# A change to a kernel

A Trainium2 kernel in raw Bass. Each change is traced through the code before it is run; then its result is given, and at the end why.

## The inputs

From the reference program:

~~~python
kernel_name = 'mk_flamingo_gated_d2_seqx_r4_3c956f'
~~~

The reference program's inputs, by name, type and shape:

~~~text
x: float32 [4, 512, 512]
ctx_1024: float32 [4, 512, 256]
g_xattn: float32 [2]
g_ffn: float32 [2]
L0_xattn_in_proj_w: float32 [512, 256]
L0_xattn_conv_w: float32 [512, 4]
L0_xattn_conv_b: float32 [512]
L0_xattn_x_proj_w: float32 [48, 512]
L0_xattn_dt_proj_w: float32 [512, 16]
L0_xattn_dt_proj_b: float32 [512]
L0_xattn_A_log: float32 [512, 16]
L0_xattn_D: float32 [512]
L0_ffn_gate_w: float32 [2048, 512]
L0_ffn_gate_b: float32 [2048]
L0_ffn_val_w: float32 [2048, 512]
L0_ffn_val_b: float32 [2048]
L0_ffn_out_w: float32 [512, 2048]
L0_ffn_out_b: float32 [512]
L1_xattn_Wq: float32 [512, 2048]
L1_xattn_Wk: float32 [256, 2048]
L1_xattn_Wv: float32 [256, 2048]
L1_xattn_Wo: float32 [2048, 512]
L1_xattn_gq: float32 [128]
L1_xattn_gk: float32 [128]
L1_ffn_gate_up_proj: float32 [4, 512, 1024]
L1_ffn_down_proj: float32 [4, 512, 512]
~~~

## The kernel

This version passes the check below. Parts that the changes do not touch are left out, as marked.

~~~python
import concourse.bass as bass
from concourse import mybir
from contextlib import ExitStack
F32 = mybir.dt.float32
BF16 = mybir.dt.bfloat16
FP8 = mybir.dt.float8e4
ALU = mybir.AluOpType
ACT = mybir.ActivationFunctionType
AXX = mybir.AxisListType.X
NB, L, DX, DC = 4, 512, 512, 256
NS = 16
HID = 2048
NH, HD = 16, 128
GH = 4
NJ = NB * NH
NE, IE = 4, 512
MAGIC = 12582912.0
EPS = 1e-5
NKS = 3
NWO = 4
NW = 3
UW = 27744
SEMS = """
p_set c_act c_dve q_abs q_sum q_mm q_thr q_cut q_rnd q_put q_raw q_part q_row
m_ip m_xp m_dt m_s m_yt m_xs m_u m_xd m_re m_ex m_ln m_da m_z m_ac m_w m_h0 m_c m_hn m_g m_x m_rv m_rs
f_t f_g f_v f_ht f_o f_x f_th f_hc f_rv f_rs f_hn f_q f_z f_sc f_ob f_pad f_p f_h f_hq f_y
x_rv x_rs x_hn x_t x_c
k_k k_v k_n k_kc k_sq k_vc k_nv k_p k_t k_tc
a_s a_q a_nq a_pt a_o a_w a_mx a_m a_nqv a_nqs a_nt a_rc a_x a_qs a_e a_ptc a_oc a_rq a_pd a_tr
e_xt e_g e_u e_d e_xc e_s e_rv e_rs e_hn e_it e_y
# ... lines 31 to 37 left out
    def __init__(self, sem):
        self.sem, self.n = sem, 0
    def up(self):
        self.n += 1
        return self.sem, 1
    def now(self):
        return self.sem, self.n
QUANT = []
for w in range(3):
    QUANT += [("abs", w, c) for c in range(4)] + [("put", w, c) for c in range(4)]
    if w == 1:
        QUANT += [("bias", 0, k) for k in range(3)]
MAMBA = [("conv", t) for t in range(4)] + [("silu", 0), ("xp", 0), ("dt", 0), ("exp", 0), ("one", 0)]
# ... lines 51 to 54 left out
    def entry(t):
        return [("e", t, 0), ("e", t, 1), ("o", t, 0), ("e", t, 2)]
# ... lines 57 to 68 left out
FFN = ffn_order()
XT = [("st", t) for t in range(4)] + [("hn", t) for t in range(4)] + [("xt", t) for t in range(4)]
LBANK = {}
# ... lines 72 to 76 left out
    for kind, t, k in FFN:
# ... lines 78 to 88 left out
KV = []
# ... lines 90 to 94 left out
KBANK = {}
# ... lines 96 to 99 left out
ATTN = [x for j in range(2) for x in [("q", j, k) for k in range(4)] + [("nq", j, 0), ("nt", j, 0)][:2 - 2 * j]]
# ... lines 101 to 121 left out
def on_pe(j):
    return j < J0 or j >= J1
ABANK = {}
# ... lines 125 to 130 left out
def expert_cols(ex):
    return [(cs, m) for cs in ((slice(0, 384), slice(384, 512)) if ex == 0 else (slice(0, 512),)) for m in range(4)]
EXP = [("ln", 0, 0)] + [("turn", 0, b) for b in range(3)] + [("gu", 0, i) for i in range(4)] + [("dn", 0, b) for b in range(3)]
# ... lines 134 to 136 left out
ENGINES = ("PE", "DVE", "ACT", "POOL", "SP", "DMA", "SUM")
def mamba(b):
    out = []
    def part(name, does, *needs):
        bank = [LBANK[x] for x in [(b, *name)] if x in LBANK]
        out.append(("M", does, [(b, *n) if isinstance(n[0], str) else n for n in needs], (b, *name), bank, bank))
    for kind, i in MAMBA:
        if kind == "conv":
            part((kind, i), [("PE", 1.75), ("ACT", 0.6), ("DVE", 2.9)], *([(b - 1, "yt", 3)] if b else []))
        elif kind in ("silu", "xp", "dt", "exp", "one"):
# ... lines 147 to 155 left out
        elif kind == "scan":
            part((kind, i), [("DVE", 2.45 if i else 4.5), ("ACT", 1.4)], ("scan", i - 1) if i else ("init", 0))
        elif kind == "out":
            part((kind, i), [("DVE", 1.3), ("POOL", 0.8), ("SUM", 5.0)])
        elif kind == "ln":
            part((kind, i), [("DVE", 1.0), ("POOL", 1.0)], *([(NB, "w", 4 * b - 5, 3)] if b > 1 else []))
        elif kind == "hn":
# ... lines 163 to 170 left out
    def part(name, does, *needs, take=(), free=()):
        out.append(("F", does, [(b, *n) if isinstance(n[0], str) else n for n in needs], (b, *name), [LBANK[(b, *x)] for x in take], [LBANK[(b, *x)] for x in free]))
    for kind, t, k in FFN:
# ... lines 174 to 198 left out
    for kind, t in XT:
# ... lines 200 to 206 left out
def weights():
    out = []
    for kind, w, c in QUANT:
        if kind == "abs":
            out.append(("Q", [("DMA", 5.0 if w else (17.0, 4.0, 9.0, 5.0)[c]), ("ACT", 2.0)], [(0, "put", w - 1, c)] if w else [], (0, kind, w, c), [], []))
        elif kind == "put":
            out.append(("Q", ([] if c else [("DMA", 8.0), ("DVE", 0.2), ("PE", 0.2), ("DVE", 0.9)]) + [("POOL", 8.0), ("ACT", 2.0)], [(0, "abs", w, 3)], (0, kind, w, c), [], []))
        else:
            out.append(("Q", [("ACT", 1.1), ("DVE", 2.4)] if c < 2 else [("DVE", 1.2)], [(0, "bias", 0, c - 1) if c else (0, "put", 1, 0)], (0, kind, w, c), [], []))
    return out
def keys():
    out, at = [], {x: n for n, x in enumerate(KV)}
    for n, x in enumerate(KV):
        b, q, kind, i = x
        bank = KBANK.get(x)
        does = {"k": [("PE", 1.75), ("ACT", 1.2)], "v": [("PE", 1.75), ("ACT", 0.6)], "n": [("PE", 3.7)], "nv": [("ACT", 0.25), ("POOL", 3.0)],
                "r": [("PE", 0.2), ("ACT", 0.3)] + ([("DMA", 8.0)] if q == 3 else [])}[kind]
        needs = {"nv": [("K", at.get((b, q, "n", 0)))], "n": [("K", at.get((b, q, "k", 3)))], "r": [("K", at.get((b, q, "nv", 0)))]}.get(kind, [])
        take = [] if kind == "nv" else [bank]
        out.append(("K", does, needs, ("K", n), take, [KBANK[b, q, "n", 0]] if kind == "nv" else [] if kind == "n" else take))
    return out
def context():
    out = []
    for kind, j, k in ATTN:
        does = {"q": [("PE", 0.86)] + ([("ACT", 1.3)] if k == 3 else []), "nq": [("PE", 0.35), ("ACT", 0.4)], "nt": [("PE", 0.2), ("ACT", 0.3), ("POOL", 1.1)], "s": [("PE", 0.86), ("DVE", 0.9)], "ex": [("ACT", 0.95)],
                "rc": [("POOL", 1.03 if k else 1.2)], "tr": [("DVE", 0.65)], "mv": [("DMA", 2.5)], "mr": [("DMA", 4.0)], "t": [("PE", 0.56), ("ACT", 0.6)], "mix": [("PE", 3.45), ("ACT", 0.6)], "w": [("PE", 3.45), ("DVE", 0.8)]}[kind]
        needs = {"q": [(j // NH, "xxt", 3)] + ([] if j else [("K", KV.index((NB - 1, 3, "n", 0)))]), "nq": [(NB, "q", j, 3)], "nt": [(NB, "nq", j, 0)], "s": [(NB, "nt", j, 0)] + ([] if j else [("K", len(KV) - 1)]) + ([(NB, "t" if on_pe(j - 2) else "tr", j - 2, 3)] if j > 1 else []), "ex": [(NB, "s", j, 3)], "rc": [(NB, "rc", j, k - 1) if k else (NB, "ex", j, 3)],
                 "t": [(NB, "rc", j, k + 1)] + ([(NB, "mix", j - 1 if j < J0 else J1 - 3, 0)] if j else []), "mix": [(NB, "t", j, 3) if on_pe(j) else (NB, "mr", j, 0)], "tr": [(NB, "rc", j, k + 1)] + ([(NB, "mv", j - 1, 0)] if j > J0 else []),
                 "mv": [(NB, "tr", j, 3)], "mr": [(NB, "mv", j, 0), (NB, "mix", max(j - 3, J0 - 1), 0)], "w": [(NB, "mix", GH * j + GH - 1, 0)]}[kind]
        bank = [ABANK[x] for x in [(kind, j, k)] if x in ABANK]
        out.append(("A", does, needs, (NB, kind, j, k), bank if kind != "q" or k == 0 else [], bank if kind != "q" or k == 3 else []))
    return out
def experts():
    out = []
    for kind, ex, p in EXP:
# ... lines 242 to 247 left out
        if ex or kind in ("next", "dn") or kind == "gu" and p >= 4:
# ... lines 249 to 253 left out
FIRST = {"PE": "MFAQKE", "DVE": "AFMQKE", "ACT": "AFMQKE", "POOL": "MAFQKE", "DMA": "QMAFKE", "SUM": "MAFQKE"}
# ... lines 255 to 263 left out
    def tell(s, e, i):
        order[e] += [s] * (i + 1 - told[s, e])
        told[s, e] = max(told[s, e], i + 1)
# ... lines 267 to 288 left out
        (t, _), s, e, i, k = best
        _, does, _, name, take, gives = streams[s][i]
# ... lines 291 to 310 left out
def flamingo(nc, A, out):
    ctx = ExitStack()
    with ctx:
        def sb(name, shape, dt=F32):
            return ctx.enter_context(nc.sbuf_tensor("s_" + name, shape, dt))
        S = {n: ctx.enter_context(nc.semaphore(n)) for n in SEMS}
        bcd = nc.dram_tensor("bc_scratch", [NB, 2 * NS, L], F32, kind="Internal").ap()
        x3d = nc.dram_tensor("x3_scratch", [NB * L, DX], F32, kind="Internal").ap()
        brd = nc.dram_tensor("bias_scratch", [128, 1024], BF16, kind="Internal").ap()
        kTd = nc.dram_tensor("k_scratch", [NJ, 128, L], F32, kind="Internal").ap()
        Vd = nc.dram_tensor("v_scratch", [NJ, 128, L], F32, kind="Internal").ap()
        ptd = nc.dram_tensor("p_scratch", [J1 - J0, 128, 4 * L], F32, kind="Internal").ap()
        rkd = nc.dram_tensor("rk_scratch", [NJ, L], F32, kind="Internal").ap()
# ... lines 324 to 344 left out
        thr = sb("thr", [128, 3])
# ... lines 346 to 348 left out
        du = sb("du", [128, 4, L])
        M = sb("M", [128, 5120])
        xd = M[0:48, 4200:4712]
        bcs = [sb(f"bc{i}", [128, 2, L]) for i in range(2)]
        st = sb("st", [128, 64])
        krs = sb("krs", [128, 64])
        U = sb("U", [128, UW])
        banks = [ctx.enter_context(nc.psum_tensor(f"p_{i}", [128, 512], F32)) for i in range(8)]
        def rep(ap, n):
            return ap.unsqueeze(1).to_broadcast([ap.shape[0], n, ap.shape[1]])
        def flat(t):
            return t[:, :, :].rearrange("p t l -> p (t l)")
        def two(ap):
            return ap.rearrange("p (t l) -> p t l", t=2)
        stg = [U[:, 0:2048], U[:, 2048:4096], flat(xr[1]), U[:, 7168:9216]]
        junk = U[:, 4096:5120].bitcast(BF16)
        raw = U[:, 5120:6144]
        rows_, part = (U[:, o:o + 512].bitcast(BF16) for o in (6144, 6656))
# ... lines 367 to 373 left out
        dA = [M[:, i * 1024:(i + 1) * 1024] for i in range(2)]
        wy = [M[:, 2048 + i * 1024:3072 + i * 1024] for i in range(NW)]
        def term(b, i):
            n = 2 * NS * b + i
            return n % NW, 16 * (n // NW + 1)
        cT = [U[:, 9216 + 1024 * i:10240 + 1024 * i].rearrange("p (t l) -> p t l", t=2) for i in range(NB)]
        wk, wv = (U[:, o:o + 1024].rearrange("p (k n) -> p k n", k=2) for o in (13312, 14336))
        ks = [U[:, 15360 + 2048 * i:17408 + 2048 * i].rearrange("p (h t) -> p h t", h=4) for i in range(NKS)]
# ... lines 382 to 393 left out
        PT = U[:, 13312:15360].rearrange("p (t n) -> p t n", t=4)
        turned = U[:, 2048:4096]
        blocks = [U[:, 13312:15360], U[:, 0:2048], M[:, 3072:5120]]
        OT = [U[:, 15360 + 512 * i:15872 + 512 * i] for i in range(NWO)]
        wo = [U[:, 17408 + 512 * i:17920 + 512 * i] for i in range(NWO)]
        kT = [U[:, 19456 + 512 * i:19968 + 512 * i] for i in range(2)]
        V = [U[:, 20480 + 512 * i:20992 + 512 * i].rearrange("p (t n) -> p t n", t=4) for i in range(2)]
# ... lines 401 to 405 left out
        aq = U[:, 27648:27744]
        wd = {n: A[n].rearrange("(k p) n -> p k n", p=128) for n in ("Wq", "Wk", "Wv", "Wo")}
        def value(j):
            return (j % 2, j // 2 + 1) if j < J0 else ((j - J0) % 3, (j - J0) // 3 + 1 + (J0 // 2 if (j - J0) % 3 < 2 else 0))
        def turns(j):
            return j + 1 if j < J0 else J0 + 1
        def head_stats(j):
            return [aq[:, 32 + 20 * (j % 3) + 4 * i:36 + 20 * (j % 3) + 4 * i] for i in range(5)]
# ... lines 414 to 422 left out
        def ebank(i):
            return 6 + i % 2 if i < 14 else i % 8
        def load_stage(e, w, c):
            src = A[("gateT", "valT", "outT")[w]].rearrange("(t p) h -> p t h", p=128)
            if w < 2:
                e.dma_start(stg[c], src[:, c, :]).then_inc(S[f"d_st{c}"], 16)
            else:
                e.dma_start(stg[c].rearrange("p (t h) -> p t h", t=4), src[:, 4 * c:4 * c + 4, :]).then_inc(S[f"d_st{c}"], 16)
        def tensor(e):
            freed = {}
            def vacant(bk):
                if bk in freed:
                    e.wait_ge(*freed[bk])
            def pe_quant():
                for kind, w, c in QUANT:
                    if kind == "put" and c == 0:
                        e.wait_ge(S["p_set"], 8)
                        e.wait_ge(S["q_sum"], w + 1)
                        vacant(6)
                        e.matmul(banks[6][:, 0:1], onesf, wab[:, 12 + w:13 + w], start=True, stop=True).then_inc(S["q_mm"], 1)
                        freed[6] = (S["q_thr"], w + 1)
                    yield
            def pe_mamba(b):
                c = bcs[0] if b else cT[0]
                for kind, i in MAMBA:
                    if kind == "conv":
# ... lines 449 to 457 left out
                        e.matmul(banks[bk][:], ipw[:, 0, i * 128:(i + 1) * 128], c[:, 0, :], start=True, stop=False)
                        e.matmul(banks[bk][:], ipw[:, 1, i * 128:(i + 1) * 128], c[:, 1, :], start=False, stop=True).then_inc(S["m_ip"], 1)
                        freed[bk] = (S["m_xs"], 4 * b + i + 1)
                    elif kind == "xp":
# ... lines 462 to 488 left out
            def bias(t, bk, group, o):
                r = slice(32 * group, 32 * group + 9)
                e.matmul(banks[bk][:], xT[t % 2][r, 4, :], brow[r, o:o + 512], start=True, stop=False)
            def product(t, bk, ch, wt):
                for k in range(4):
                    ins = e.matmul(banks[bk][:], xT[t % 2][:, k, :], wt[:, k, ch * 512:(ch + 1) * 512], start=False, stop=(k == 3))
                return ins
# ... lines 496 to 543 left out
            def pe_turn(b):
                for kind, t in XT:
                    if kind == "xt":
                        bk = LBANK[b, "xt", t]
                        vacant(bk)
                        e.wait_ge(S["x_hn"], 4 * b + t + 1)
                        for k in range(4):
                            ins = e.transpose(banks[bk][:, k * 128:(k + 1) * 128], ltmp[t][:, k * 128:(k + 1) * 128], identf[:])
                        ins.then_inc(S["x_t"], 1)
                        freed[bk] = (S["x_c"], 4 * b + t + 1)
                    yield
# ... lines 555 to 654 left out
                def turn(ex, bs):
                    nonlocal i
                    for b in bs:
                        bk = ebank(i)
                        i += 1
                        vacant(bk)
                        e.wait_ge(S["e_hn"], 4 * ex + b + 1)
                        for k in range(4):
                            ins = e.transpose(banks[bk][:, k * 128:(k + 1) * 128], etmp[b][:, k * 128:(k + 1) * 128], identf[:])
                        ins.then_inc(S["e_xt"], 1)
                        freed[bk] = (S["e_xc"], 4 * ex + b + 1)
# ... lines 666 to 705 left out
        def vector(e):
            v = Chain(S["dve_own"])
            def rowstat(src, dst, tmp, rv):
                e.bn_stats(tmp, src).then_inc(*v.up())
                e.wait_ge(*v.now())
                e.bn_aggr(dst, tmp).then_inc(*v.up())
                e.wait_ge(*v.now())
                e.tensor_scalar(dst[:, 1:2], dst[:, 1:2], EPS, None, ALU.add).then_inc(S[rv], 1)
            def constants():
                e.wait_ge(S["c_act"], 2)
                e.tensor_scalar(Aneg, Aneg, -1.0, None, ALU.mult).then_inc(S["c_dve"], 1)
                e.tensor_scalar(obt[:], obt[:], gts[:, 2:3], None, ALU.mult).then_inc(S["c_dve"], 1)
                e.tensor_tensor(gqk[:, 0:1], gqk[:, 0:1], gqk[:, 1:2], ALU.mult).then_inc(S["c_dve"], 1)
                e.wait_ge(S["c_dve"], 3)
                e.tensor_scalar(gqk[:, 0:1], gqk[:, 0:1], HD ** -0.5, None, ALU.mult).then_inc(S["c_dve"], 1)
            def dve_quant():
                for kind, w, c in QUANT:
                    if kind == "put":
                        if c == 0:
                            e.wait_ge(S["q_abs"], 4 * w + 4)
                            e.tensor_reduce(wab[:, 12 + w:13 + w], wab[:, 4 * w:4 * w + 4], AXX, ALU.add).then_inc(S["q_sum"], 1)
                            e.wait_ge(S["q_mm"], w + 1)
                            e.tensor_scalar(gam[:, w:w + 1], banks[6][:, 0:1], 1.0 / (DX * HID), EPS, ALU.mult, ALU.max).then_inc(*v.up())
                            e.wait_ge(*v.now())
                            e.reciprocal(thr[:, w:w + 1], gam[:, w:w + 1]).then_inc(S["q_thr"], 1)
                            e.wait_ge(S["q_thr"], w + 1)
                            if w < 2:
                                e.wait_ge(S["d_raw"], 128)
                                r = raw[:, 512 * w:512 * w + 512]
                                e.tensor_scalar(r, r, thr[:, w:w + 1], None, ALU.mult).then_inc(S["q_raw"], 1)
                    elif kind == "bias":
                        if c < 2:
                            e.wait_ge(S["q_part"], c + 1)
                            if c == 0:
                                e.tensor_scalar(rows_, part, pick[:, 0:1], None, ALU.mult).then_inc(*v.up())
                            else:
                                e.wait_ge(*v.now())
                                e.scalar_tensor_tensor(rows_, part, pick[:, 1:2], rows_, ALU.mult, ALU.add).then_inc(*v.up())
                            e.tensor_tensor(raw, raw, part, ALU.subtract).then_inc(S["q_raw"], 1)
                        else:
                            e.wait_ge(*v.now())
                            e.wait_ge(S["q_raw"], 4)
                            e.scalar_tensor_tensor(rows_, raw, pick[:, 2:3], rows_, ALU.mult, ALU.add).then_inc(S["q_row"], 1)
                    yield
            def dve_mamba(b):
                x = xr[b % 2]
                for kind, i in MAMBA:
                    if kind == "conv":
# ... lines 754 to 757 left out
                        e.wait_ge(*v.now())
                        e.wait_ge(S["m_xs"], 4 * b + i + 1)
                        e.tensor_scalar(ac[:, i, :], xs_[:, i, 0:512], cw[:, i, 0:1], cb[:, i:i + 1], ALU.mult, ALU.add).then_inc(*v.up())
                        for k in range(1, 4):
# ... lines 762 to 766 left out
                        e.tensor_scalar(M1, M0, 1.0, None, ALU.add).then_inc(S["m_w"], 1)
                        if b == 0:
                            constants()
                    elif kind == "soft":
                        ts = slice(i // 4 * 2, i // 4 * 2 + 2)
                        if i == 0:
                            e.wait_ge(S["m_ln"], b + 1)
                            e.wait_ge(S["m_re"], 4 * b + 4)
                        if i % 4 == 0:
                            e.scalar_tensor_tensor(M1[:, ts], M1[:, ts], 1.0, M0[:, ts], ALU.subtract, ALU.subtract).then_inc(*v.up())
                        else:
# ... lines 778 to 780 left out
                            elif i % 4 == 2:
                                e.tensor_tensor(dl[:, ts, :], dl[:, ts, :], du[:, ts, :], ALU.add).then_inc(*v.up())
                            else:
                                ins = e.tensor_tensor(du[:, ts, :], dl[:, ts, :], u[:, ts, :], ALU.mult)
                                ins.then_inc(*v.up())
                                e.memset(two(dA[i // 4])[:, :, 0:1], 0.0).then_inc(S["m_h0"], 1)
                    elif kind == "mul":
                        n, g = divmod(i, 2)
                        if g == 0:
                            e.wait_ge(S[f"d_bc{n % 2}"], 32 * ((NS * b + n) // 2 + 1))
                        if i >= NW:
                            s, count = term(b, i - NW)
                            e.wait_ge(S[f"d_w{s}"], count)
                        e.tensor_tensor(two(wy[term(b, i)[0]]), du[:, 2 * g:2 * g + 2, :], rep(bcs[n % 2][:, 0, :], 2), ALU.mult).then_inc(*v.up())
                    elif kind == "scan":
                        w = wy[term(b, i)[0]]
                        e.wait_ge(*v.now())
                        e.wait_ge(S["m_da"], 64 * b + 2 * i + 2)
                        e.tensor_tensor_scan(w, dA[i % 2], w, 0.0, ALU.mult, ALU.add).then_inc(S["m_s"], 1)
                        if i == 0:
                            e.wait_ge(S["m_h0"], 2 * b + 2)
                            for t in range(4):
                                e.tensor_scalar(u[:, t, :], u[:, t, :], Dv[:, t:t + 1], None, ALU.mult).then_inc(*v.up())
                    elif kind == "out":
                        n, g = divmod(i, 2)
                        w = two(wy[term(b, i)[0]])
                        e.wait_ge(S["m_s"], 32 * b + i + 1)
                        e.tensor_tensor(w, w, rep(bcs[n % 2][:, 1, :], 2), ALU.mult).then_inc(S["m_c"], 1)
                    elif kind == "ln":
                        if i == 0:
                            e.wait_ge(S[f"d_x{b % 2}"], 16 * (b // 2 + 1))
                        rowstat(x[:, i, :], st[:, 8 * i:8 * i + 2], st[:, 8 * i + 2:8 * i + 8], "m_rv")
                    elif kind == "hn":
                        if i == 0:
                            for k in range(2 * NS - NW, 2 * NS):
                                s, count = term(b, k)
                                e.wait_ge(S[f"d_w{s}"], count)
                        e.wait_ge(S["m_rs"], 4 * b + i + 1)
                        e.tensor_scalar(M1[:, i, :], x[:, i, :], st[:, 8 * i:8 * i + 1], st[:, 8 * i + 1:8 * i + 2], ALU.subtract, ALU.mult).then_inc(S["m_hn"], 1)
                    elif kind == "gate":
                        for t in range(4):
                            e.wait_ge(S["m_z"], 4 * b + t + 1)
                            e.tensor_tensor(M0[:, t, :], u[:, t, :], M1[:, t, :], ALU.mult).then_inc(S["m_g"], 1)
                    elif kind == "yt":
                        e.wait_ge(S["m_yt"], 4 * b + i + 1)
                        e.scalar_tensor_tensor(x[:, i, :], banks[LBANK[b, "yt", i]][:], gts[:, 0:1], x[:, i, :], ALU.mult, ALU.add).then_inc(S["m_x"], 1)
                    yield
            def quant_row(src, amax, dst, sc, mul, done):
                e.tensor_scalar(sc[:, 0:1], amax, mul, EPS, ALU.mult, ALU.max).then_inc(*v.up())
                e.wait_ge(*v.now())
                e.reciprocal(sc[:, 1:2], sc[:, 0:1]).then_inc(*v.up())
                e.wait_ge(*v.now())
                e.tensor_scalar(sc[:, 1:2], sc[:, 1:2], 127.0 * mul, None, ALU.mult).then_inc(*v.up())
                e.wait_ge(*v.now())
                e.tensor_scalar(src, src, sc[:, 1:2], MAGIC, ALU.mult, ALU.add).then_inc(*v.up())
                e.wait_ge(*v.now())
                n = src.shape[1] // len(done)
                for i, up in enumerate(done):
                    e.tensor_scalar(dst[:, n * i:n * i + n], src[:, n * i:n * i + n], MAGIC, 127.0, ALU.subtract, ALU.min).then_inc(*up)
            def dve_ffn(b):
                x = xr[b % 2]
                for kind, t, k in FFN:
                    xt, qt, f = x[:, t, :], fq[:, 32 * t:32 * t + 32], 4 * b + t
                    if kind == "e" and k == 0:
                        if t == 0:
                            e.wait_ge(S["m_x"], 4 * b + 4)
                        rowstat(xt, qt[:, 0:2], qt[:, 2:8], "f_rv")
                    elif kind == "e" and k == 1:
                        if t == 0 and b == 0:
                            e.wait_ge(S["q_put"], 12)
                        e.wait_ge(S["f_rs"], f + 1)
                        e.tensor_scalar(xn, xt, qt[:, 0:1], qt[:, 1:2], ALU.subtract, ALU.mult).then_inc(S["f_hn"], 1)
                        e.wait_ge(S["f_hn"], f + 1)
                        e.tensor_reduce(qt[:, 8:9], xn, AXX, ALU.max, apply_absolute_value=True).then_inc(*v.up())
                        e.wait_ge(*v.now())
                        if f:
# ... lines 857 to 862 left out
                        for i in range(3):
# ... lines 864 to 867 left out
                            if i < 2:
                                e.wait_ge(*v.now())
                                e.tensor_tensor(qt[:, 22 + i:23 + i], p, z[:, 0, 3 * i:3 * i + 1], ALU.subtract).then_inc(*v.up())
                                p = qt[:, 22 + i:23 + i]
                        e.tensor_scalar(qt[:, 12:13], qt[:, 10:11], gam[:, 0:1], 0.5 / 127.0, ALU.mult, ALU.mult).then_inc(*v.up())
                        e.tensor_scalar(qt[:, 13:14], qt[:, 10:11], gam[:, 1:2], 2.0 / 127.0, ALU.mult, ALU.mult).then_inc(*v.up())
                        e.wait_ge(*v.now())
                        e.tensor_tensor(qt[:, 13:14], qt[:, 13:14], qt[:, 12:13], ALU.mult).then_inc(S["f_sc"], 1)
                    elif kind == "m" and k % 2 == 1:
# ... lines 877 to 888 left out
                        e.wait_ge(S["f_h"], i + 1)
                        e.tensor_reduce(qt[:, 24 + ch:25 + ch], h[:, ch * 512:(ch + 1) * 512], AXX, ALU.max, apply_absolute_value=True).then_inc(*v.up())
                    elif kind == "l" and k == 0:
                        e.wait_ge(*v.now())
                        e.tensor_reduce(qt[:, 16:17], qt[:, 24:28], AXX, ALU.max).then_inc(*v.up())
                        e.wait_ge(*v.now())
                        if f:
                            e.wait_ge(S["f_ht"], 4 * f)
                        quant_row(h, qt[:, 16:17], hq, qt[:, 18:20], 0.5, [(S["f_hq"], 1)] * 2)
                        e.tensor_scalar(qt[:, 20:21], qt[:, 18:19], gam[:, 2:3], 1.0 / 127.0, ALU.mult, ALU.mult).then_inc(*v.up())
                        e.wait_ge(*v.now())
                        e.tensor_scalar(qt[:, 20:21], qt[:, 20:21], gts[:, 2:3], None, ALU.mult).then_inc(*v.up())
                    elif kind == "l" and k == 4:
                        e.wait_ge(S["f_o"], f + 1)
                        e.wait_ge(S["f_ob"], f + 1)
                        e.wait_ge(*v.now())
                        e.scalar_tensor_tensor(xt, banks[LBANK[b, "o", t]][:], qt[:, 20:21], xt, ALU.mult, ALU.add).then_inc(S["f_y"], 1)
                    yield
            def dve_turn(b):
                x = xr[b % 2]
                for kind, t in XT:
                    if kind == "st":
                        if t == 0:
                            e.wait_ge(S["f_y"], 4 * b + 4)
                        rowstat(x[:, t, :], aq[:, 8 * t:8 * t + 2], aq[:, 8 * t + 2:8 * t + 8], "x_rv")
                    elif kind == "hn":
                        e.wait_ge(S["x_rs"], 4 * b + t + 1)
                        e.tensor_scalar(ltmp[t], x[:, t, :], aq[:, 8 * t:8 * t + 1], aq[:, 8 * t + 1:8 * t + 2], ALU.subtract, ALU.mult).then_inc(S["x_hn"], 1)
                    yield
            def dve_keys():
                for _ in KV:
                    yield
            def dve_attn():
                for kind, j, k in ATTN:
                    mx, nm, sm, rc, rq = head_stats(j)
                    if kind == "s":
# ... lines 925 to 932 left out
                        e.tensor_tensor_reduce(out=Pm[j % 2][:, k, :], in0=banks[ABANK[kind, j, k]][:], in1=rkb[j % 2], scale=rq[:, k:k + 1], scalar=-3.0e38,
                                               op0=ALU.mult, op1=ALU.max, accum_out=mx[:, k:k + 1]).then_inc(S["a_mx"], 1)
                        if k == 3:
                            e.wait_ge(S["a_mx"], 4 * j + 4)
# ... lines 937 to 948 left out
            def dve_experts():
# ... lines 950 to 964 left out
                for kind, ex, p in EXP:
# ... lines 966 to 989 left out
                    else:
# ... lines 991 to 993 left out
                        e.wait_ge(S["e_d"], 4 * ex + p + 1)
                        e.scalar_tensor_tensor(x, banks[bk][:], gts[:, 3:4], x, ALU.mult, ALU.add).then_inc(S["e_y"], 1)
                    yield
            streams = {"Q": dve_quant(), "M": (x for b in range(NB) for x in dve_mamba(b)), "F": (x for b in range(NB) for g in (dve_ffn(b), dve_turn(b)) for x in g),
# ... lines 998 to 1000 left out
        def scalar(e):
            v = Chain(S["act_own"])
            def constants():
                e.wait_ge(S["d_const"], 64)
                e.activation(gts[:], gts[:], ACT.Tanh).then_inc(S["c_act"], 1)
                e.activation(Aneg, Aneg, ACT.Exp).then_inc(S["c_act"], 1)
            def act_quant():
                for kind, w, c in QUANT:
                    if kind == "abs":
                        i = 4 * w + c
                        e.wait_ge(S[f"d_st{c}"], 16 * (w + 1))
                        if i:
                            e.wait_ge(S["q_abs"], i)
                        e.activation(junk, stg[c], ACT.Abs, accum_out=wab[:, i:i + 1]).then_inc(S["q_abs"], 1)
                    elif kind == "put":
                        i = 4 * w + c
                        dst = (wqg, wqv)[w][:, c, :] if w < 2 else wqo[:, 4 * c:4 * c + 4, :].rearrange("p t h -> p (t h)")
                        e.wait_ge(S["q_rnd"], i + 1)
                        e.activation(dst, stg[c], ACT.Copy, bias=-MAGIC, saturate=False).then_inc(S["q_put"], 1)
                        if w < 2:
                            e.wait_ge(S["q_put"], i + 1)
# ... lines 1022 to 1026 left out
            def act_mamba(b):
                def decay(i):
                    n, g = divmod(i, 2)
                    av = two(dA[i % 2])
                    if i >= 2:
                        e.wait_ge(S["m_s"], 32 * b + i - 1)
                    else:
                        e.wait_ge(S["m_h0"], 2 * b + i + 1)
                    for t in range(2):
                        e.activation(av[:, t, 1:512], dl[:, 2 * g + t, 1:512], ACT.Exp, scale=Aneg[:, 2 * g + t, n:n + 1]).then_inc(S["m_da"], 1)
                for kind, i in MAMBA:
                    if kind == "conv":
                        if i == 0 and b:
                            e.wait_ge(S["m_x"], 4 * b)
                        e.wait_ge(S["m_ip"], 4 * b + i + 1)
                        e.copy(xs_[:, i, 3:515], banks[LBANK[b, "conv", i]][:]).then_inc(S["m_xs"], 1)
# ... lines 1043 to 1096 left out
            def act_turn(b):
                for kind, t in XT:
                    if kind == "xt":
                        if t == 0 and b >= 2:
                            e.wait_ge(S["a_q"], NH * (b - 1))
                        e.wait_ge(S["x_t"], 4 * b + t + 1)
                        e.copy(axT[b % 2][:, :, t * 128:(t + 1) * 128], banks[LBANK[b, "xt", t]][:].rearrange("p (k t) -> p k t", k=4)).then_inc(S["x_c"], 1)
                    yield
# ... lines 1105 to 1176 left out
                def turn(ex, bs):
                    nonlocal i
                    for b in bs:
                        bk = ebank(i)
                        i += 1
                        e.wait_ge(S["e_xt"], 4 * ex + b + 1)
                        if ex >= 2 and b == 0:
                            e.wait_ge(S["e_u"], 8 + 4 * (ex - 2))
                        e.copy(exT[ex % 2][:, :, b * 128:(b + 1) * 128], banks[bk][:].rearrange("p (k t) -> p k t", k=4)).then_inc(S["e_xc"], 1)
# ... lines 1186 to 1210 left out
        def gpsimd(e):
            def setup():
                e.memset(ones[:], 1.0).then_inc(S["p_set"], 1)
                e.memset(onesf, 1.0).then_inc(S["p_set"], 1)
                e.memset(mhalf[:], -0.5).then_inc(S["p_set"], 1)
                e.memset(mone[:], -1.0).then_inc(S["p_set"], 1)
                e.memset(identf[:], 0.0).then_inc(S["p_set"], 1)
                e.wait_ge(S["p_set"], 5)
                e.affine_select(out=identf[:], in_=identf[:], compare_op=ALU.not_equal, fill=1.0, base=0,
                                pattern=[[-1, 128]], channel_multiplier=1).then_inc(S["p_set"], 1)
                e.wait_ge(S["p_set"], 6)
                e.tensor_copy(identb[:], identf[:]).then_inc(S["p_set"], 1)
                e.memset(raw, 0.0).then_inc(S["p_set"], 1)
            def power(ap, wait, done):
                e.wait_ge(*wait)
                e.tensor_tensor(ap, ap, mhalf[:, 0:ap.shape[1]], ALU.pow).then_inc(S[done], 1)
            def pool_quant():
                for kind, w, c in QUANT:
                    if kind == "put":
                        i, src = 4 * w + c, stg[c]
                        if c == 0:
                            e.wait_ge(S["q_thr"], w + 1)
                        e.tensor_scalar(src, src, thr[:, w:w + 1], 1.0, ALU.mult, ALU.min).then_inc(S["q_cut"], 1)
                        e.wait_ge(S["q_cut"], i + 1)
                        e.tensor_scalar(src, src, -1.0, MAGIC, ALU.max, ALU.add).then_inc(S["q_rnd"], 1)
                    yield
            def pool_mamba(b):
                for kind, i in MAMBA:
                    if kind == "ln":
                        power(st[:, 8 * i + 1:8 * i + 2], (S["m_rv"], 4 * b + i + 1), "m_rs")
                    elif kind == "out":
                        g, (s, _) = i % 2, term(b, i)
                        e.wait_ge(S["m_c"], 32 * b + i + 1)
                        if i >= 2:
                            last, count = term(b, i - 2)
                            e.wait_ge(S[f"d_w{last}"], count)
                        e.dma_start(u[:, 2 * g:2 * g + 2, :], two(wy[s]), accum_op=ALU.add).then_inc(S[f"d_w{s}"], 16)
                    yield
            def pool_ffn(b):
                x = xr[b % 2]
                for kind, t, k in FFN:
                    f, qt = 4 * b + t, fq[:, 32 * t:32 * t + 32]
                    if kind == "e" and k == 0:
                        if f == 0:
                            e.wait_ge(S["d_rows"], 16)
                            e.memset(xb[:, 512:640], 0.0).then_inc(S["f_pad"], 1)
                        power(qt[:, 1:2], (S["f_rv"], f + 1), "f_rs")
                    elif kind == "o":
                        if f == 0:
                            e.wait_ge(S["c_dve"], 2)
                        e.wait_ge(S["f_hn"], f + 1)
                        e.tensor_tensor(x[:, t, :], x[:, t, :], obt[:], ALU.add).then_inc(S["f_ob"], 1)
                    yield
            def pool_turn(b):
                for kind, t in XT:
                    if kind == "st":
                        power(aq[:, 8 * t + 1:8 * t + 2], (S["x_rv"], 4 * b + t + 1), "x_rs")
                    yield
            def pool_keys():
                for b, q, kind, i in KV:
                    if kind == "nv":
                        power(krs[:, 16 * b:16 * b + 16], (S["k_nv"], NB * q + b + 1), "k_p")
                    yield
            def pool_attn():
                for kind, j, k in ATTN:
# ... lines 1276 to 1283 left out
                    elif kind == "rc":
                        e.wait_ge(S["a_rc"], j + 1)
                        P = Pm[j % 2][:, k - 1, :]
# ... lines 1287 to 1289 left out
                def rows(ex, bs):
                    for b in bs:
                        power(st[:, 8 * b + 1:8 * b + 2], (S["e_rv"], 4 * ex + b + 1), "e_rs")
# ... lines 1293 to 1309 left out
            def load_x(b):
                e.dma_start(xr[b % 2][:], A["x"][b].rearrange("(t p) d -> p t d", p=128)).then_inc(S[f"d_x{b % 2}"], 16)
            def ctx_view(b):
                return A["ctxT"][b].rearrange("(t p) l -> p t l", p=128)
            def load_ipw():
                e.dma_start(ipw, A["ipwT"].rearrange("(t p) e -> p t e", p=128)).then_inc(S["d_ipw"], 16)
                e.dma_start(dtw, A["dtwT"]).then_inc(S["d_dtw"], 16)
            def load_kw(q):
                if q:
                    e.wait_ge(S["k_k"], 4 * NB * q)
                e.dma_start(wk, wd["Wk"][:, :, q * 512:q * 512 + 512]).then_inc(S["d_kw"], 16)
            def load_vw(q):
                if q:
                    e.wait_ge(S["k_v"], 4 * NB * q)
                e.dma_start(wv, wd["Wv"][:, :, q * 512:q * 512 + 512]).then_inc(S["d_vw"], 16)
# ... lines 1325 to 1345 left out
            def sp_quant():
                for kind, w, c in QUANT:
                    if kind == "abs" and w == 0 and c >= 2:
                        load_stage(e, w, c)
                    if (kind, w, c) == QUANT[-1]:
                        e.wait_ge(S["q_row"], 1)
                        e.dma_start(brd, rows_).then_inc(S["d_rows"], 16)
                    yield
            def sp_mamba(b):
                def spread(n):
                    kk = NS * b + n
                    if kk >= 2:
                        e.wait_ge(S["m_c"], 2 * kk - 2)
                    if n == 0 and b:
                        e.wait_ge(S["m_ip"], 4 * b + 4)
                    for i in range(2):
                        e.dma_start(bcs[n % 2][:, i, :], bcd[b, i * NS + n].partition_broadcast(128)).then_inc(S[f"d_bc{n % 2}"], 16)
# ... lines 1363 to 1379 left out
            def sp_ffn(b):
                for kind, t, k in FFN:
                    if kind == "e" and t == 0 and k == 0 and b == 0:
                        e.wait_ge(S["q_put"], 12)
                        e.wait_ge(S["d_rows"], 16)
                        e.dma_start(brow, brd).then_inc(S["d_rows"], 16)
                    yield
            def sp_turn(b):
                for _ in XT:
                    yield
# ... lines 1390 to 1425 left out
            def load_wq(j):
                e.dma_start(wqq[j % 2], wd["Wq"][:, :, j % NH * 128:j % NH * 128 + 128]).then_inc(S[f"d_wq{j % 2}"], 16)
            def load_wo(j):
                e.dma_start(wo[j % NWO], wd["Wo"][:, j % NH, :]).then_inc(S[f"d_wo{j % NWO}"], 16)
            def load_k(j):
                e.dma_start(kT[j % 2], kTd[j]).then_inc(S[f"d_kt{j % 2}"], 16)
            def load_rk(j):
                e.dma_start(rkb[j % 2], rkd[j].partition_broadcast(128)).then_inc(S[f"d_rb{j % 2}"], 16)
            def load_v(j):
                e.dma_start(V[value(j)[0]], Vd[j].rearrange("p (k d) -> p k d", k=4)).then_inc(S[f"d_v{value(j)[0]}"], 16)
            def fetch_w(ex):
                e.dma_start(egu[ex], A["gate_up"][ex].rearrange("(k p) n -> p k n", p=128)).then_inc(S[f"d_ew{ex}"], 16)
                e.dma_start(edn[ex], A["down"][ex].rearrange("(k p) n -> p k n", p=128)).then_inc(S[f"d_ew{ex}"], 16)
# ... lines 1439 to 1491 left out
            def fetch_x(ex, bs):
                for b in bs:
                    e.dma_start(xr[ex % 2][:, b, :], x3v[ex, b]).then_inc(S[f"d_ex{ex % 2}"], 16)
            def sp_experts():
                for kind, ex, p in EXP:
                    if kind == "ln":
                        e.wait_ge(S["d_x3"], 64 * 3)
                        fetch_x(0, range(3))
                    elif kind == "gu" and p == 0 and 0 < ex < NE - 1:
                        e.wait_ge(S[f"d_out{(ex + 1) % 2}"], 64 * ((ex + 1) // 2))
                        fetch_x(ex + 1, range(NB))
                    elif kind == "dn":
                        e.wait_ge(S["e_y"], 4 * ex + p + 1)
                        e.dma_start(ov[ex, :, p, :], xr[ex % 2][:, p, :]).then_inc(S[f"d_out{ex % 2}"], 16)
                    yield
# ... lines 1507 to 1516 left out
        def _(e):
            tensor(e)
        @block.vector
        def _(e):
            vector(e)
        @block.scalar
        def _(e):
            scalar(e)
        @block.gpsimd
        def _(e):
            gpsimd(e)
        @block.sync
        def _(e):
            sync(e)
def kernel(**inputs):
# ... lines 1532 to 1554 left out
    for name, a in host.items():
        a = np.ascontiguousarray(a)
        arrays[f"in_{name}"] = a
        aps[name] = nc.dram_tensor(f"in_{name}", a.shape, mybir.dt.from_np(a.dtype), kind="ExternalInput").ap()
    o = nc.dram_tensor("out_x", (NB, L, DX), F32, kind="ExternalOutput").ap()
# ... lines 1560 to 1563 left out
~~~

## The check

Each version is built for the chip and then run in the instruction-level simulator with its race detector on. The run must end, and the outputs must be finite and agree with the reference within bounds. A version can fail by a data race, a semaphore race, a deadlock, NaN or inf, wrong values, a read of memory that it has not written, or a refusal by the build. The simulator fills memory that was never written with NaN and refuses most reads of bytes that still belong to an earlier tile.

## Change 1, to the kernel above

~~~diff
--- before.py
+++ after.py
@@ -44,7 +44,8 @@
         return self.sem, self.n
 QUANT = []
 for w in range(3):
-    QUANT += [("abs", w, c) for c in range(4)] + [("put", w, c) for c in range(4)]
+    QUANT += [("abs", w, c) for c in range(4)] + [("thr", w, 0)]
+    QUANT += [x for c in range(5) for x in [("rnd", w, c), ("clip", w, c)][:2 - c // 2] + [("put", w, c - 1)][:c] if x[2] < 4]
     if w == 1:
         QUANT += [("bias", 0, k) for k in range(3)]
 MAMBA = [("conv", t) for t in range(4)] + [("silu", 0), ("xp", 0), ("dt", 0), ("exp", 0), ("one", 0)]
@@ -156,7 +157,7 @@
         elif kind == "scan":
             part((kind, i), [("DVE", 2.45 if i else 4.5), ("ACT", 1.4)], ("scan", i - 1) if i else ("init", 0))
         elif kind == "out":
-            part((kind, i), [("DVE", 1.3), ("POOL", 0.8), ("SUM", 5.0)])
+            part((kind, i), [("DVE", 1.3)] + ([("POOL", 0.8), ("SUM", 5.0)] if b else [("POOL", 2.6)]))
         elif kind == "ln":
             part((kind, i), [("DVE", 1.0), ("POOL", 1.0)], *([(NB, "w", 4 * b - 5, 3)] if b > 1 else []))
         elif kind == "hn":
@@ -209,8 +210,14 @@
     for kind, w, c in QUANT:
         if kind == "abs":
             out.append(("Q", [("DMA", 5.0 if w else (17.0, 4.0, 9.0, 5.0)[c]), ("ACT", 2.0)], [(0, "put", w - 1, c)] if w else [], (0, kind, w, c), [], []))
+        elif kind == "thr":
+            out.append(("Q", [("DMA", 8.0), ("DVE", 0.2), ("PE", 0.2), ("DVE", 1.0)], [(0, "abs", w, 3)], (0, kind, w, c), [], []))
+        elif kind == "rnd":
+            out.append(("Q", [("ACT", 2.0)], [(0, "thr", w, 0)], (0, kind, w, c), [], []))
+        elif kind == "clip":
+            out.append(("Q", [("DVE", 1.3)], [(0, "rnd", w, c)], (0, kind, w, c), [], []))
         elif kind == "put":
-            out.append(("Q", ([] if c else [("DMA", 8.0), ("DVE", 0.2), ("PE", 0.2), ("DVE", 0.9)]) + [("POOL", 8.0), ("ACT", 2.0)], [(0, "abs", w, 3)], (0, kind, w, c), [], []))
+            out.append(("Q", [("ACT", 2.0)], [(0, "clip", w, c)], (0, kind, w, c), [], []))
         else:
             out.append(("Q", [("ACT", 1.1), ("DVE", 2.4)] if c < 2 else [("DVE", 1.2)], [(0, "bias", 0, c - 1) if c else (0, "put", 1, 0)], (0, kind, w, c), [], []))
     return out
@@ -435,7 +442,7 @@
                     e.wait_ge(*freed[bk])
             def pe_quant():
                 for kind, w, c in QUANT:
-                    if kind == "put" and c == 0:
+                    if kind == "thr":
                         e.wait_ge(S["p_set"], 8)
                         e.wait_ge(S["q_sum"], w + 1)
                         vacant(6)
@@ -720,8 +727,7 @@
                 e.tensor_scalar(gqk[:, 0:1], gqk[:, 0:1], HD ** -0.5, None, ALU.mult).then_inc(S["c_dve"], 1)
             def dve_quant():
                 for kind, w, c in QUANT:
-                    if kind == "put":
-                        if c == 0:
+                    if kind == "thr":
                             e.wait_ge(S["q_abs"], 4 * w + 4)
                             e.tensor_reduce(wab[:, 12 + w:13 + w], wab[:, 4 * w:4 * w + 4], AXX, ALU.add).then_inc(S["q_sum"], 1)
                             e.wait_ge(S["q_mm"], w + 1)
@@ -733,6 +739,9 @@
                                 e.wait_ge(S["d_raw"], 128)
                                 r = raw[:, 512 * w:512 * w + 512]
                                 e.tensor_scalar(r, r, thr[:, w:w + 1], None, ALU.mult).then_inc(S["q_raw"], 1)
+                    elif kind == "clip":
+                        e.wait_ge(S["q_rnd"], 4 * w + c + 1)
+                        e.tensor_scalar(stg[c], stg[c], MAGIC - 1.0, MAGIC + 1.0, ALU.max, ALU.min).then_inc(S["q_cut"], 1)
                     elif kind == "bias":
                         if c < 2:
                             e.wait_ge(S["q_part"], c + 1)
@@ -1012,10 +1021,14 @@
                         if i:
                             e.wait_ge(S["q_abs"], i)
                         e.activation(junk, stg[c], ACT.Abs, accum_out=wab[:, i:i + 1]).then_inc(S["q_abs"], 1)
+                    elif kind == "thr":
+                        e.wait_ge(S["q_thr"], w + 1)
+                    elif kind == "rnd":
+                        e.activation(stg[c], stg[c], ACT.Copy, bias=MAGIC, scale=thr[:, w:w + 1]).then_inc(S["q_rnd"], 1)
                     elif kind == "put":
                         i = 4 * w + c
                         dst = (wqg, wqv)[w][:, c, :] if w < 2 else wqo[:, 4 * c:4 * c + 4, :].rearrange("p t h -> p (t h)")
-                        e.wait_ge(S["q_rnd"], i + 1)
+                        e.wait_ge(S["q_cut"], i + 1)
                         e.activation(dst, stg[c], ACT.Copy, bias=-MAGIC, saturate=False).then_inc(S["q_put"], 1)
                         if w < 2:
                             e.wait_ge(S["q_put"], i + 1)
@@ -1225,14 +1238,7 @@
                 e.wait_ge(*wait)
                 e.tensor_tensor(ap, ap, mhalf[:, 0:ap.shape[1]], ALU.pow).then_inc(S[done], 1)
             def pool_quant():
-                for kind, w, c in QUANT:
-                    if kind == "put":
-                        i, src = 4 * w + c, stg[c]
-                        if c == 0:
-                            e.wait_ge(S["q_thr"], w + 1)
-                        e.tensor_scalar(src, src, thr[:, w:w + 1], 1.0, ALU.mult, ALU.min).then_inc(S["q_cut"], 1)
-                        e.wait_ge(S["q_cut"], i + 1)
-                        e.tensor_scalar(src, src, -1.0, MAGIC, ALU.max, ALU.add).then_inc(S["q_rnd"], 1)
+                for _ in QUANT:
                     yield
             def pool_mamba(b):
                 for kind, i in MAMBA:
@@ -1244,7 +1250,11 @@
                         if i >= 2:
                             last, count = term(b, i - 2)
                             e.wait_ge(S[f"d_w{last}"], count)
-                        e.dma_start(u[:, 2 * g:2 * g + 2, :], two(wy[s]), accum_op=ALU.add).then_inc(S[f"d_w{s}"], 16)
+                        y = u[:, 2 * g:2 * g + 2, :]
+                        if b:
+                            e.dma_start(y, two(wy[s]), accum_op=ALU.add).then_inc(S[f"d_w{s}"], 16)
+                        else:
+                            e.tensor_tensor(y, y, two(wy[s]), ALU.add).then_inc(S[f"d_w{s}"], 16)
                     yield
             def pool_ffn(b):
                 x = xr[b % 2]
~~~

### Trace

1. The diff in order.
   - `QUANT`: per `w`, four "abs", a new "thr", then a comprehension producing "rnd", "clip" and "put".
   - `mamba`: cost model of "out" only; batch 0 is charged to POOL.
   - `weights`: cost entries and needs for "thr", "rnd", "clip", "put".
   - `pe_quant`: key changes to "thr"; bank 6, `q_mm`.
   - `dve_quant`: threshold work moves to "thr" (`q_sum`, `q_thr`, `q_raw`, `gam`, `thr`, `wab`). A new "clip" on `stg[c]` waits `q_rnd` and raises `q_cut`.
   - `act_quant`: "thr" waits `q_thr`; "rnd" writes `stg[c]` and raises `q_rnd`; "put" now waits `q_cut` at `i + 1`.
   - `pool_quant`: all work removed.
   - `pool_mamba`: for `b == 0` the add into `u` is a Pool `tensor_tensor`, raising `d_w{s}` by 16.

2. `QUANT` expanded by hand. The inner list is `[("rnd", w, c), ("clip", w, c)][:2 - c // 2] + [("put", w, c - 1)][:c]`, filtered by `x[2] < 4`.
   - c=0: the slice is `[:2]`, the put slice is `[:0]`. Result: rnd 0, clip 0.
   - c=1: `[:2]` and `[:1]`. Result: rnd 1, clip 1, put 0.
   - c=2: `2 - 2 // 2` = 1. Result: rnd 2, put 1.
   - c=3: `2 - 3 // 2` = 1. Result: rnd 3, put 2.
   - c=4: `2 - 4 // 2` = 0. Result: put 3.
   The floor division binds tighter than the subtraction, and the filter only removes items. Each `w` therefore has four rnd, four put and only two clip items; clip 2 and clip 3 never appear.

3. Does another line raise `q_cut` for the missing clips? The old increment was in `pool_quant` (`.then_inc(S["q_cut"], 1)` once per put), and that body is now `for _ in QUANT: yield`. The printed increment is the new one in `dve_quant`, under `elif kind == "clip"`. It runs only when `QUANT` holds such an item: c=0 and c=1. Per `w` the counter gains 2, so its total over the three weights is 6, where the last put waits for 12.

4. ACT for w=0. After "thr" (`q_thr` >= 1), rnd 0 and rnd 1 raise `q_rnd` to 1 and 2. DVE clip 0 waits `q_rnd` >= 1 and clip 1 waits >= 2, giving `q_cut` = 2. Put 0 waits `q_cut` >= 1 and passes. Rnd 2 makes `q_rnd` 3; put 1 waits `q_cut` >= 2 and passes. Rnd 3 makes `q_rnd` 4. Put 2 has `i` = 2 and runs `e.wait_ge(S["q_cut"], i + 1)`, that is 3, with the counter at 2.

5. Could a clip of w=1 supply the third increment that put 2 needs? DVE clip 0 of w=1 waits `q_rnd` >= 5. The fifth rnd is an ACT item after put 2 and put 3 of w=0 in `QUANT`. DVE's own "thr" for w=1 also waits `q_abs` >= 8, raised by ACT "abs" items later in that stream. Each stream is a generator taken in its own order, so interleaving with "M" or "F" cannot move an item past put 2 within Q. The engine queue cannot bypass the wait either. No increment is reachable: put 2 can never pass its wait, so `q_put` never reaches 12, for which DVE waits in `dve_ffn`.

6. Scheduler side: "put" in `weights` needs `(0, "clip", w, c)`, and for c=2 that name does not exist in the stream. How `plan` handles an unmet name is in left-out lines. The printed facts are a dependency that is never satisfied there and a wait that is never met in the instruction stream. Either way the missing step is the same.

7. The threshold path. PE "thr" waits `q_sum` = w+1 and writes bank 6; DVE reads it after `q_mm`. The moved DVE block keeps its waits, including `q_thr` before `raw` is scaled. The `thr` column is read by ACT as a scale after ACT's own wait on `q_thr`. The Trainium skill's ScalarE page allows a `[128,1]` pointer scale with an immediate bias. This closes.

8. Removed Pool block: is `stg[c]` still ordered? ACT rnd writes `stg[c]` after `q_thr`, which DVE raises only after `q_abs` >= 4w+4, so all abs reads are finished. DVE clip waits the matching `q_rnd`; put 0 and put 1 wait the matching `q_cut`. For chunks 2 and 3 the count blocks before any unclipped read. No race appears ahead of the stall.

9. Arithmetic of the new order: scaling plus `MAGIC` rounds to an integer, then the clamp is to `MAGIC - 1.0` and `MAGIC + 1.0`, then `-MAGIC` gives -1, 0 or 1. Rounding before clamping matches clamping first. Both bounds are exact in fp32, since `MAGIC` is 1.5 * 2^23. This closes.

10. `pool_mamba` for `b == 0`. All operands are fp32 in SBUF, so Pool may take them. For i=0 the wait is `m_c` >= 1; for i >= 2 it also waits the term i-2 on `d_w`. With `NW` = 3, term i=0 has slot 0 count 16, i=3 has slot 0 count 32: one increment of 16 per term, so DVE's wait `d_w{s}` >= count still matches. Is 16 legal on a compute instruction? The Trainium skill's overview says compute semaphores go by 1, and DMA ones by 16. That leaves a small chance of a refusal, though no printed line shows a builder check on it. The single jump of 16 satisfies the count only when the add completes.

11. Weighing. The missing clip 2 and clip 3 leave `q_cut` at 2 while ACT's put 2 of the first weight requires 3. This holds on every schedule. The 16-step compute increment is only a possible refusal. No data race or wrong value is reached before the stall. The forecast is a deadlock, at `e.wait_ge(S["q_cut"], i + 1)` or already in the order-building that looks for the absent clip.

Verdict before the run: it deadlocks (chance of passing: 3 in 100).

### Result

The version deadlocked.

~~~text
DeadlockException: Deadlock detected!
simulate(): machine quiescent with 29 timeline(s) still parked — deadlock:
  core 0 I-11528: parked on SemWait { wait: SyncWait { sync_type: semaphore, id: 135, ant_name: Some("f_t"), wait_mode: sem_ge_imm, wait_value: Some(1), wait_reg: None }, receive_overhead_ns: 8 }
  core 0 I-14355: parked on SemWait { wait: SyncWait { sync_type: semaphore, id: 216, ant_name: Some("d_rows"), wait_mode: sem_ge_imm, wait_value: Some(16), wait_reg: None }, receive_overhead_ns: 35 }
  core 0 I-15823: parked on SemWait { wait: SyncWait { sync_type: semaphore, id: 109, ant_name: Some("q_put"), wait_mode: sem_ge_imm, wait_value: Some(12), wait_reg: None }, receive_overhead_ns: 0 }
  core 0 I-7053: parked on SemWait { wait: SyncWait { sync_type: semaphore, id: 109, ant_name: Some("q_put"), wait_mode: sem_ge_imm, wait_value: Some(12), wait_reg: None }, receive_overhead_ns: 11 }
  core 0 I-835: parked on SemWait { wait: SyncWait { sync_type: semaphore, id: 146, ant_name: Some("f_q"), wait_mode: sem_ge_imm, wait_value: Some(1), wait_reg: None }, receive_overhead_ns: 29 }
[cut]
~~~

## Trying a fix

Steps 2 to 4 found it: only clips 0 and 1 exist, so `q_cut` stops at 2 while put 2 needs 3. The printed waits are for `q_put` at 12, beside `f_t`, `d_rows` and `f_q`; none of them is on `q_cut`. `QUANT` must hold all four clips.

~~~diff
--- before.py
+++ after.py
@@ -46,5 +46,5 @@
 for w in range(3):
     QUANT += [("abs", w, c) for c in range(4)] + [("thr", w, 0)]
-    QUANT += [x for c in range(5) for x in [("rnd", w, c), ("clip", w, c)][:2 - c // 2] + [("put", w, c - 1)][:c] if x[2] < 4]
+    QUANT += [x for c in range(5) for x in [("rnd", w, c), ("clip", w, c)] + [("put", w, c - 1)][:c] if x[2] < 4]
     if w == 1:
         QUANT += [("bias", 0, k) for k in range(3)]
~~~

Without the slice, the filter drops only rnd 4 and clip 4. Each weight gets four rnd, four clip and four put items, so `q_rnd`, `q_cut` and `q_put` all reach 12, and each put follows its clip. The build already accepted the increment of 16 on Pool. The remaining risk is a fault behind the stall, in the batch 0 adds into `u` or in left-out lines that relied on the old Pool work. Chance of passing: 82 in 100.

The patched version stopped with an error in the simulator.

~~~text
RuntimeError: Attempt to update semaphore #205 d_w2 in software dma but it must start at 0 and instead its value is 160
~~~

### A second try, on top of the first

The first fault is gone; one that it hid now shows. A software DMA needs its semaphore to start at 0, but `d_w2` holds 160. Batch 0 uses slot 2 for terms 2, 5, ..., 29: ten Pool adds of 16. Batch 1 begins at n = 32, and 32 % 3 = 2, so its first accumulating DMA meets that 160. The change's `.then_inc(S[f"d_w{s}"], 16)` on `tensor_tensor` set it off; slots 0 and 1, at 176, would follow. A repair has to give the adds a counter that no DMA uses, move all three printed waits, and rebase the DMA counts by 11, 11 and 10 terms. `p_set` ends setup at 8 and is raised by Pool alone in the printed lines, so it can count adds without another semaphore.

~~~diff
--- before.py
+++ after.py
@@ -383,5 +383,12 @@
         def term(b, i):
             n = 2 * NS * b + i
-            return n % NW, 16 * (n // NW + 1)
+            skip = (2 * NS + NW - 1 - n % NW) // NW if b else 0
+            return n % NW, 16 * (n // NW + 1 - skip)
+        def wait_sum(e, b, i):
+            if b:
+                s, count = term(b, i)
+                e.wait_ge(S[f"d_w{s}"], count)
+            else:
+                e.wait_ge(S["p_set"], 9 + i)
         cT = [U[:, 9216 + 1024 * i:10240 + 1024 * i].rearrange("p (t l) -> p t l", t=2) for i in range(NB)]
         wk, wv = (U[:, o:o + 1024].rearrange("p (k n) -> p k n", k=2) for o in (13312, 14336))
@@ -799,6 +806,5 @@
                             e.wait_ge(S[f"d_bc{n % 2}"], 32 * ((NS * b + n) // 2 + 1))
                         if i >= NW:
-                            s, count = term(b, i - NW)
-                            e.wait_ge(S[f"d_w{s}"], count)
+                            wait_sum(e, b, i - NW)
                         e.tensor_tensor(two(wy[term(b, i)[0]]), du[:, 2 * g:2 * g + 2, :], rep(bcs[n % 2][:, 0, :], 2), ALU.mult).then_inc(*v.up())
                     elif kind == "scan":
@@ -823,6 +829,5 @@
                         if i == 0:
                             for k in range(2 * NS - NW, 2 * NS):
-                                s, count = term(b, k)
-                                e.wait_ge(S[f"d_w{s}"], count)
+                                wait_sum(e, b, k)
                         e.wait_ge(S["m_rs"], 4 * b + i + 1)
                         e.tensor_scalar(M1[:, i, :], x[:, i, :], st[:, 8 * i:8 * i + 1], st[:, 8 * i + 1:8 * i + 2], ALU.subtract, ALU.mult).then_inc(S["m_hn"], 1)
@@ -1249,11 +1254,10 @@
                         e.wait_ge(S["m_c"], 32 * b + i + 1)
                         if i >= 2:
-                            last, count = term(b, i - 2)
-                            e.wait_ge(S[f"d_w{last}"], count)
+                            wait_sum(e, b, i - 2)
                         y = u[:, 2 * g:2 * g + 2, :]
                         if b:
                             e.dma_start(y, two(wy[s]), accum_op=ALU.add).then_inc(S[f"d_w{s}"], 16)
                         else:
-                            e.tensor_tensor(y, y, two(wy[s]), ALU.add).then_inc(S[f"d_w{s}"], 16)
+                            e.tensor_tensor(y, y, two(wy[s]), ALU.add).then_inc(S["p_set"], 1)
                     yield
             def pool_ffn(b):
~~~

Every `d_w` now starts at 0 for batch 1, where n = 32, 33 and 34 each give a count of 16. Batch 0 term i makes `p_set` 9 + i, ending at 40, and waits for 8 still count only the setup, which precedes the adds on Pool. The slots of `wy` stay the same. The risks are a left-out wait on batch 0's `d_w`, another left-out use of `p_set`, or an ordering lost with the old Pool work. Chance of passing: 80 in 100.

The patched version passed the check.

The pass confirms both repairs together: the first patched run had ended in another error instead of the deadlock, and the rebased `d_w` counts and the `p_set` counter now agree with every wait in the run; a chip did not run it. The patch cures the faults and gives up nothing of the change. `p_set` now carries setup and batch 0's adds; that no left-out line disturbs it, or waits for batch 0's `d_w`, was a guess, borne out only by the pass.

## Why change 1 failed

The rule for the first fault comes from the code: a wait must have enough increments reachable before it. Before the change, the Pool "put" body raised `q_cut` and `q_rnd` once for every put, so producer and consumer shared one item of `QUANT`. The change made "clip" an item of its own, and the slice could then drop it while its put stayed.

A chip would hang too, because the count is missing from the instruction streams themselves; not run.

The second rule comes from the second message: the semaphore of a software DMA must be 0 at its first DMA use; the Trainium skill's DMA page says of a DMA semaphore in general that it is dedicated and must be 0 at first DMA use. Before the change only the accumulating DMAs raised `d_w` in the printed lines, so each started at 0. Keeping the counts right in steps of 16 did not satisfy this rule.

The trace in hindsight. Steps 2 to 4 found the missing clips, and their counts hold.

Step 6 holds in "a dependency that is never satisfied there": the name `(0, "clip", w, 2)` is indeed absent; but the order was completed all the same, because a program with numbered instructions reached the simulator. This also closes the alternative in step 11 of a stop in the order-building.

Step 10 asked whether the counts still match and whether the build would refuse an increment of 16 on a compute instruction. The build accepted it, and the counts did match the waits of batch 0. What the step missed is batch 1: its software DMAs take over semaphores that Pool has already raised, and the simulator refuses that. Step 11 therefore weighed the wrong risk, behind a stall that hid the real one. The patched version has neither: its Pool add raises `p_set` by 1. The results do not show what a chip does with an increment of 16.

To carry over. When a step is split into sub-steps by a sliced list expression, expand it for every index and count each kind, then compare the increments each kind supplies with the value every consumer waits for. When an instruction other than a DMA raises a semaphore that software DMAs raise too, check also that the semaphore is still 0 at its first DMA.
